# A change to a kernel

A Trainium2 kernel in raw Bass. Each change is traced through the code before it is run; then its result is given, and at the end why.

## The inputs

From the reference program:

~~~python
kernel_name = 'mk_conv_preact_d2_conv_nchw256_r4_45886f'
~~~

The reference program's inputs, by name, type and shape:

~~~text
x: float32 [8, 64, 16, 16]
L0_conv_W_qkv: float32 [256, 64]
L0_conv_b_qkv: float32 [256]
L0_conv_W1: float32 [32, 64]
L0_conv_b1: float32 [32]
L0_conv_W2: float32 [64, 32]
L0_conv_b2: float32 [64]
L0_conv_Wp: float32 [64, 64]
L0_conv_bp: float32 [64]
L1_conv_w_om: float32 [108, 64, 3, 3]
L1_conv_b_om: float32 [108]
L1_conv_w_dcn: float32 [64, 64, 3, 3]
~~~

## The kernel

This version passes the check below. Parts that the changes do not touch are left out, as marked.

~~~python
import concourse.bass as bass
from concourse import mybir
from contextlib import ExitStack
B, C, H, W = 8, 64, 16, 16
HW = H * W
HALVES = 2
J = B // HALVES
P = HALVES * C
N = J * HW
ALL = B * HW
TAPS = 9
PH, PW = H + 2, W + 2
HEADS, HD = 8, 8
SCALE = float(HD) ** -0.5
EPS = 1e-5
GC = 2
DG = 4
CG = C // DG
PAIRS = (TAPS + 1) // 2
OM = 3 * DG * TAPS
ND = DG * TAPS
STACK = 3 * ND
STRIP = 4
STRIPS = H // STRIP
WROWS = P // W
REACH = 2
SHIFTS = 5
FIRST_ROW = -(1 + REACH) - WROWS * (SHIFTS // 2)
SROWS = (STRIPS - 1) * STRIP + 2 + WROWS
TROWS = WROWS * (SHIFTS - 1) + SROWS
BANK = 512
OUTS = ALL // BANK
HF = HW // 2
CHUNKS = 3
TC = TAPS // CHUNKS
CONV = [0, 1, 2, 3]
TAPSTEPS = 6
CENTER = SHIFTS // 2
POOL_TAPS = 3
STEPS = 9
T = B * STEPS
RING = 12
HX = 6
LEAD = 4
BLOCKS = 5 * 3
WGROUPS = J * BLOCKS // 4
BY_POOL = (1, 3, 5, 7)
YW = [2 * HW, 2 * HW, HW]
MSLOT = 3 * BANK + 3 * HW
MASKS = {0: {4: 0, 8: 1}, 1: {0: 2, 2: 3, 4: 4, 8: 5}}
CHUNK, VALS = 6, 3
SEL_Y = {1: 0, 3: 1, 7: 2}
FINAL = 5
def bank_of(b):
    blk, kj = divmod(b, 3)
    ki, dp = divmod(blk, 2)
    return ki, dp, kj, 3 * ki + kj
def relu_count(t, pool):
    return sum((k % STEPS in BY_POOL) == pool for k in range(t + 1))
def seventh(i, m):
    at = i * STEPS + m - 1
    while at >= 0:
        i, m = divmod(at, STEPS)
        if m in SEL_Y and i + 1 < B:
            return "y", 3 * (i + 1) + SEL_Y[m] + 1
        if m == FINAL and i:
            return "f", i
        if m in MASKS[i % 2] and i // 2 + 1 < len(CONV):
            return "m", CHUNK * (i // 2 + 1) + MASKS[i % 2][m] + 1
        at -= 1
    return "y", 3
def bass_local_attention_then_deformable_conv(nc, x, cf, wom, sel16, rows16, out):
    fp32, bf16, fp16 = mybir.dt.float32, mybir.dt.bfloat16, mybir.dt.float16
    i32, u16 = mybir.dt.int32, mybir.dt.uint16
    ALU = mybir.AluOpType
    ACT = mybir.ActivationFunctionType
    AX = mybir.AxisListType
    KEPT = [("gnp", P), ("gnd", P), ("ident", P), ("wfin", PAIRS * C), ("fold", C), ("bias", 8), ("table", SHIFTS)]
    ATTENTION = [("wqkv", 4 * P), ("w1", P), ("w2", P), ("wp", P), ("headsum", 2 * 32)]
    with ExitStack() as ctx:
        def sb(name, shape, dt=fp32):
            return ctx.enter_context(nc.sbuf_tensor(name, shape, dt))
        def sem(name):
            return ctx.enter_context(nc.semaphore(name))
        def views(words, *names):
            out_, at = {}, 0
            for key, n in names:
                out_[key] = words[:, at:at + n]
                at += n
            assert at <= words.shape[1], (at, words.shape)
            return out_
        kept = sb("kept", [P, sum(n for _, n in KEPT)])
        cst = views(kept, *KEPT)
        gnp, gnd, ident, bias, table = (cst[k] for k in ("gnp", "gnd", "ident", "bias", "table"))
        bcast = sb("bcast", [P, (2 * DG + 2 * J) * P], fp16)
        minus_by = sb("minus_by", [P, 2 * DG * P], fp16)
        selx2 = sb("selx2", [STACK + 2, 2 * TAPS * P], bf16)
        sely = sb("s_sely", [STACK + 2, PAIRS * P], bf16)
        selm = sb("s_selm", [STACK + 2, 3 * P + 3 * C], bf16)
        wa = sb("wa", [P, 3 * C])
        wb = sb("wb", [P, 6 * C])
# ... lines 102 to 110 left out
        PAD = J * PH * PW
# ... lines 112 to 126 left out
        ATT = [("pooled", N), ("q", N), ("chans", N), ("hidden", N), ("img", PAD), ("kpad", PAD), ("hsum", J * PH * W),
# ... lines 128 to 132 left out
        xs, masks = v["xs"], v["masks"]
        hx = sb("hx_selx", [P, HX * BANK])
        selx = hx[0:STACK + 2, 0:TAPS * P // 2].bitcast(bf16)
        haty2 = sb("haty", [P, 2 * PAIRS * HW], fp16)
        haty = [haty2[:, k * PAIRS * HW:(k + 1) * PAIRS * HW] for k in range(2)]
        phi, plo = haty2[:, 0:TAPS * HF], haty2[:, TAPS * HF:2 * TAPS * HF]
        disty = sb("disty", [P, 2 * BANK])
        tall = sb("tall", [P, J * TROWS * W])
# ... lines 141 to 144 left out
        ybias = sb("ybias", [P, 1])
        x2seq = sb("x2seq", [C, ALL])
        ps = ctx.enter_context(nc.psum_tensor("ps", [P, 8 * BANK], fp32))
        def bank(i, n=1):
            return ps[:, i * BANK:(i + n) * BANK]
        def images(t, w=HW):
            return t[:, :].rearrange("p (j n) -> p j n", j=J)
        def padded(t):
            return t[:, :].rearrange("p (j r c) -> p j r c", j=J, r=PH)
        def shifted(t, tap):
            return padded(t)[:, :, tap // 3:tap // 3 + H, tap % 3:tap % 3 + W]
        def halfimages(ap, c):
            return grid(ap)[:, 2 * c:2 * c + 2]
        def grid(ap):
            return ap.rearrange("p (j r c) -> p j r c", j=J, r=H)
        def block_diagonal(n):
            return xs[:, n * P:(n + 1) * P]
        def transposed(g, d):
            return bank(g % 4)[0:C].rearrange("p (g d c) -> p g d c", d=2, c=CG)[:, :, d]
        def window_groups(g, d):
            rows = xs[d * C:(d + 1) * C, g * BANK:(g + 1) * BANK]
            return rows.rearrange("p (g d c) -> p g d c", d=2, c=CG)[:, :, d]
        def by_matrix(t, a, dp):
            return t[:, (2 * a + dp) * 2 * P:(2 * a + dp + 1) * 2 * P]
        def mask_columns(t, tap):
            return t[:, tap // 2 * P:(tap // 2 + 1) * P].rearrange("p (d e c) -> p e d c", d=DG, e=2)[:, tap % 2]
        def mask_slice(c, k):
            at = c % 2 * MSLOT
            if k < 3:
                return masks[:, at + k * BANK:at + (k + 1) * BANK]
            return masks[:, at + 3 * BANK + (k - 3) * HW:at + 3 * BANK + (k - 2) * HW]
        def mask_of(i, part):
            c, side_ = divmod(i, 2)
            at = c % 2 * MSLOT
            if part < 2:
                m = masks[:, at:at + 3 * BANK].rearrange("p (k i n) -> p k i n", k=3, i=2)[:, :, side_, part * HF:(part + 1) * HF]
            else:
                m = masks[:, at + 3 * BANK:at + MSLOT].rearrange("p (k i n) -> p k i n", k=3, i=2)[:, :, side_]
            return m.rearrange("p k (s n) -> p s k n", s=2)
        s_x = [sem("s_x0"), sem("s_x1")]
        s_cst, s_wom, s_sel, s_rows = sem("s_cst"), sem("s_wom"), sem("s_sel"), sem("s_rows")
        s_zero = sem("s_zero")
        s_bn = sem("s_bn")
        s_kept, s_bcast, s_byd, s_selxd = sem("s_kept"), sem("s_bcast"), sem("s_byd"), sem("s_selxd")
        s_perm, s_wtap, s_wzero, s_wfin = sem("s_perm"), sem("s_wtap"), sem("s_wzero"), sem("s_wfin")
        s_stats, s_pair, s_eps, s_rstd = sem("s_stats"), sem("s_pair"), sem("s_eps"), sem("s_rstd")
        s_pool, s_qkv, s_ev, s_chans = sem("s_pool"), sem("s_qkv"), sem("s_ev"), sem("s_chans")
# ... lines 192 to 200 left out
        s_stack = {k: [sem(f"s_{k}stack{n}") for n in range(len(CONV))] for k in "xym"}
        s_amaxed = sem("s_amaxed")
        s_amax, s_amaxT, s_choice = sem("s_amax"), sem("s_amaxT"), sem("s_choice")
        s_spread, s_minus, s_xszero = sem("s_spread"), sem("s_minus"), sem("s_xszero")
        s_staged, s_ybias = sem("s_staged"), sem("s_ybias")
        s_tr, s_xsa, s_xsd = sem("s_tr"), sem("s_xsa"), sem("s_xsd")
        s_mb, s_mask = sem("s_mb"), sem("s_mask")
        s_sely, s_absy, s_hiy, s_uy, s_loy = (sem(n) for n in ("s_sely", "s_absy", "s_hiy", "s_uy", "s_loy"))
# ... lines 209 to 213 left out
        PER = {s_selx: T, s_absx: T, s_hxa: relu_count(T - 1, False), s_hxp: relu_count(T - 1, True), s_by: T, s_mult: T,
# ... lines 215 to 217 left out
        def reach(eng, signal, n, it):
            if not isinstance(it, int):
                eng.wait_ge(signal, it * PER[signal] + n)
            elif n > 0:
                eng.wait_ge(signal, n)
        def settled(eng, it):
            if not isinstance(it, int):
                eng.sem_inc(s_settled, 1)
        QKV = [(0, 0), (1, 0), (0, 1), (1, 1), (3, 0), (3, 1), (2, 0), (2, 1)]
        QK = 4
        BORDER = [2, 0, 3, 1] + list(range(4, TAPS))
        PB = [4, 6, 0]
        block = ctx.enter_context(nc.Block())
        @block.sync
        def _(sp):
            for c in range(2):
                sp.dma_start(xin[:, c * BANK:(c + 1) * BANK], x[:, c * BANK:(c + 1) * BANK]).then_inc(s_x[c], 16)
            sp.dma_start(bcast[:, 2 * DG * P:], sel16["bcast"][:, 3 * DG * P:]).then_inc(s_bcast, 16)
            sp.dma_start(womt[:, :], wom).then_inc(s_wom, 16)
            sp.dma_start(selx.bitcast(u16), sel16["selx"]).then_inc(s_selxd, 16)
            by = sel16["bcast"][:, DG * P:3 * DG * P].rearrange("p (g d a q x) -> p g a q d x", g=2, d=2, a=2, q=2)
            for a in range(2):
                for dp in range(2):
                    for half in range(2):
                        dst = by_matrix(bcast, a, dp)[:, half * P:(half + 1) * P].rearrange("p (d x) -> p d x", d=2)
                        sp.dma_start(dst, by[:, dp, a, half]).then_inc(s_byd, 16)
            sp.dma_start(sely[:, :].bitcast(u16), sel16["sely"]).then_inc(s_sel, 16)
            for k in range(3):
                for a in range(2):
                    sp.dma_start(selm[:, k * P + a * C:k * P + (a + 1) * C].bitcast(u16).rearrange("p (d c) -> p d c", d=DG),
                                 mask_columns(sel16["selm"], 3 * a + k)).then_inc(s_sel, 16)
                sp.dma_start(selm[:, 3 * P + k * C:3 * P + (k + 1) * C].bitcast(u16).rearrange("p (d c) -> p d c", d=DG),
                             mask_columns(sel16["selm"], 6 + k)).then_inc(s_sel, 16)
            for k in "xym":
                sp.dma_start(stack[k][STACK:STACK + 2, :].bitcast(u16), rows16["x" if k == "x" else "y"]).then_inc(s_rows, 16)
            sp.wait_ge(s_x2, 2)
            for h in range(HALVES):
                sp.dma_start(x2seq[:, :].rearrange("c (j h n) -> c j h n", j=J, h=HALVES)[:, :, h, :],
                             images(x2)[h * C:(h + 1) * C]).then_inc(s_x2seq, 16)
            for n in CONV:
                sp.wait_ge(s_parts, n + 1)
                for k in "xym":
                    row = "myx".index(k)
                    for i in range(3):
                        sp.dma_start(stack[k][i * ND:(i + 1) * ND, n * BANK:(n + 1) * BANK],
                                     parts[row * ND:(row + 1) * ND, n % 2, i]).then_inc(s_stack[k][n], 16)
            for n, c in enumerate([OUTS - 1] + list(range(OUTS - 1))):
                sp.wait_ge(s_y, n + 1)
                sp.dma_start(out[:, c * BANK:(c + 1) * BANK], x2seq[:, c * BANK:(c + 1) * BANK]).then_inc(s_out, 16)
            sp.wait_ge(s_out, 16 * OUTS)
        @block.gpsimd
        def _(pool):
            nc.gpsimd.memset(img[:, :], 0.0).then_inc(s_zero, 1)
            nc.gpsimd.memset(hsum[:, :], 0.0).then_inc(s_zero, 1)
            nc.gpsimd.memset(minushalf[:, :], -0.5).then_inc(s_zero, 1)
            nc.gpsimd.memset(kpad[:, :], 0.0).then_inc(s_zero, 1)
            nc.gpsimd.memset(vpad[:, :], 0.0).then_inc(s_zero, 1)
            nc.gpsimd.memset(wb[:, :], 0.0).then_inc(s_wzero, 1)
            nc.gpsimd.memset(dup[0], 0.0).then_inc(s_zero, 1)
            nc.gpsimd.memset(dup[1], 0.0).then_inc(s_zero, 1)
            pool.wait_ge(s_zero, 7)
            pool.wait_ge(s_eps, 1)
            nc.gpsimd.tensor_tensor(rstd[:, :], vareps[:, :], minushalf[:, :], ALU.pow).then_inc(s_rstd, 1)
            pool.wait_ge(s_pool, 2)
            nc.gpsimd.memset(tall[:, :], 0.0).then_inc(s_zero, 1)
            for c in range(2):
                pool.wait_ge(s_ev, 2 + 2 * c)
                for t in range(TAPS - POOL_TAPS, TAPS):
                    nc.gpsimd.tensor_tensor(halfimages(prod[:, t * N:(t + 1) * N], c), halfimages(q[:, :], c),
                                            shifted(kpad, t)[:, 2 * c:2 * c + 2], ALU.mult).then_inc(s_prodpool, 1)
            pool.wait_ge(s_byd, 16 * 8)
            nc.gpsimd.tensor_scalar(minus_by[:, :], bcast[:, 0:2 * DG * P], -1.0, None, ALU.mult).then_inc(s_minus, 1)
            pool.wait_ge(s_log, 2 * TAPS)
            pool.wait_ge(s_down, 2)
            nc.gpsimd.memset(xs[:, :], 0.0).then_inc(s_xszero, 1)
            pool.wait_ge(s_ev, 8)
            for t in range(2):
                pool.wait_ge(s_pbcopy, t + 1)
                nc.gpsimd.tensor_tensor(grid(prod[:, t * N:(t + 1) * N]), grid(prod[:, t * N:(t + 1) * N]),
                                        shifted(vpad, t), ALU.mult).then_inc(s_pvpool, 1)
            pool.wait_ge(s_pvpool, 2)
            nc.gpsimd.tensor_tensor(prod[:, 0:N], prod[:, 0:N], prod[:, N:2 * N], ALU.add).then_inc(s_pvpool, 1)
            pool.wait_ge(s_pv, 6)
            nc.gpsimd.tensor_tensor(prod[:, 6 * N:7 * N], prod[:, 6 * N:7 * N], prod[:, 7 * N:8 * N],
                                    ALU.add).then_inc(s_pvpool, 1)
            pool.wait_ge(s_selxd, 16)
            for dp in range(2):
                for d2 in range(2):
                    at = (2 * dp + d2) * W
                    src = selx.rearrange("p (t c) -> p t c", t=TAPS)[:, :, at:at + W]
                    dst = selx2[:, dp * TAPS * P:(dp + 1) * TAPS * P].rearrange(
                        "p (t d r x) -> p t d r x", t=TAPS, d=2, r=4)[:, :, d2]
                    nc.gpsimd.tensor_copy(dst, src.unsqueeze(2).to_broadcast([STACK + 2, TAPS, 4, W])).then_inc(s_spread, 1)
            pool.wait_ge(s_eps, 2)
            nc.gpsimd.tensor_tensor(rstd[:, :], vareps[:, :], minushalf[:, :], ALU.pow).then_inc(s_rstd, 1)
            def low_y(i, e, hats, it):
                k, w = 3 * i + e, YW[e]
                reach(pool, s_hxp, hats, it)
                d = disty[C:P, k % 2 * BANK:k % 2 * BANK + w]
                hi = haty[i % 2][C:P, e * BANK:e * BANK + w]
                reach(pool, s_hiy, k + 1, it)
                settled(pool, it)
                nc.gpsimd.tensor_scalar(d, d, 1.0, 0.0, ALU.min, ALU.max).then_inc(s_uy, 1)
                reach(pool, s_uy, 2 * k + 1, it)
                settled(pool, it)
                nc.gpsimd.tensor_scalar(d, d, -1.0, 1.0, ALU.add, ALU.mult).then_inc(s_uy, 1)
                reach(pool, s_uy, 2 * k + 2, it)
                nc.gpsimd.tensor_tensor(hi, d, hi, ALU.add).then_inc(s_loy, 1)
            def minus_hat_x(t, lows, it):
                reach(pool, s_loy, lows, it)
                h = hx[:, t % HX * BANK:(t % HX + 1) * BANK]
                reach(pool, s_absx, t + 1, it)
                settled(pool, it)
                nc.gpsimd.tensor_scalar(h, h, 1.0, 0.0, ALU.min, ALU.max).then_inc(s_nearx, 1)
                reach(pool, s_nearx, relu_count(t, True), it)
                settled(pool, it)
                nc.gpsimd.tensor_scalar(h, h, -1.0, 1.0, ALU.add, ALU.mult).then_inc(s_hxp, 1)
            def sampling(it):
                for e in range(3):
# ... lines 337 to 359 left out
        def _(act):
# ... lines 361 to 381 left out
            def out_of_qkv(n):
                t, c = QKV[n]
                dst = {0: halfimages(q[:, :], c), 1: shifted(kpad, 4)[:, 2 * c:2 * c + 2],
                       2: shifted(vpad, 4)[:, 2 * c:2 * c + 2], 3: halfimages(chans[:, :], c)}[t]
                act.wait_ge(s_qkv, n + 1)
                nc.scalar.activation(dst, bank(2 * t + c).rearrange("p (j r c) -> p j r c", j=2, r=H), ACT.Identity,
                                     bias=bias[:, t:t + 1], scale=1.0 / TAPS).then_inc(s_ev, 1)
# ... lines 389 to 418 left out
            def offsets(n):
                act.wait_ge(s_conv, n + 1)
                if n >= 2:
                    act.wait_ge(s_amaxed, n - 1)
                o = om[:, n % 2 * BANK:(n % 2 + 1) * BANK]
                nc.scalar.activation(o, bank(4 + n % 2 * 2)[0:OM], ACT.Identity, bias=bias[0:OM, 7:8]).then_inc(s_omraw, 1)
                act.wait_ge(s_omraw, n + 1)
                nc.scalar.activation(o[0:ND], o[0:ND], ACT.Tanh, scale=0.5).then_inc(s_om, 1)
            def window_out(g, it):
                reach(act, s_tr, g + 1, it)
                for d in range(2):
                    ins = nc.scalar.copy(window_groups(g, d), transposed(g, d))
                ins.then_inc(s_xsa, 1)
            def mask_out(c, k, src, it):
                reach(act, s_mb, CHUNK * c + k + 1, it)
                if c >= 2:
                    reach(act, s_vals, VALS * 2 * (c - 1), it)
                nc.scalar.copy(mask_slice(c, k), src[:, 0:BANK if k < 3 else HW]).then_inc(s_mask, 1)
            def distance_y(i, e, it):
                k, w = 3 * i + e, YW[e]
                reach(act, s_sely, k + 1, it)
                reach(act, s_loy, k - 1, it)
                d = disty[:, k % 2 * BANK:k % 2 * BANK + w]
                nc.scalar.activation(d, bank(7)[:, 0:w], ACT.Abs, bias=ybias[:, :]).then_inc(s_absy, 1)
                reach(act, s_absy, k + 1, it)
                reach(act, s_by, STEPS * (i - 1), it)
                nc.scalar.activation(haty[i % 2][:, e * BANK:e * BANK + w], d, ACT.Relu, bias=1.0,
                                     scale=-1.0).then_inc(s_hiy, 1)
            def distance_x(t, it):
                h = hx[:, t % HX * BANK:(t % HX + 1) * BANK]
                reach(act, s_selx, t + 1, it)
                reach(act, s_mult, t - HX + 1, it)
                nc.scalar.activation(h, bank(5), ACT.Abs).then_inc(s_absx, 1)
                if t % STEPS not in BY_POOL:
                    reach(act, s_absx, t + 1, it)
                    nc.scalar.activation(h, h, ACT.Relu, bias=1.0, scale=-1.0).then_inc(s_hxa, 1)
            def sampling(it):
                for t in range(T):
                    i, m = divmod(t, STEPS)
                    if t + LEAD < T:
                        distance_x(t + LEAD, it)
                    if m in SEL_Y and i + 1 < B:
                        distance_y(i + 1, SEL_Y[m], it)
                    if m in MASKS[i % 2] and i // 2 + 1 < len(CONV):
                        mask_out(i // 2 + 1, MASKS[i % 2][m], bank(7), it)
            offsets(0)
            act.wait_ge(s_xszero, 1)
            for g in range(0, 8, 2):
                window_out(g, 0)
            offsets(1)
            for g in range(8, WGROUPS, 2):
                window_out(g, 0)
            offsets(2)
            act.wait_ge(s_ybias, 1)
            act.wait_ge(s_spread, 4)
            distance_y(0, 0, 0)
            distance_x(0, 0)
            distance_y(0, 1, 0)
# ... lines 477 to 486 left out
            with act.If(passes > 1):
                with act.Fori(1, passes) as it:
                    act.wait_ge(s_acc, it * B)
                    for g in range(0, WGROUPS, 2):
                        window_out(g, it)
                    for k in range(CHUNK):
                        mask_out(0, k, bank(k % 4), it)
                    act.wait_ge(s_ybias, it + 1)
                    for e in range(3):
                        distance_y(0, e, it)
                    for t in range(LEAD):
# ... lines 498 to 500 left out
        def _(dve):
            chain = [0]
            def link(ins):
                chain[0] += 1
                ins.then_inc(s_dve, 1)
                dve.wait_ge(s_dve, chain[0])
            def norm_stats(src, j):
                for i in (j, j + 1):
                    nc.vector.bn_stats(halfstat[:, 6 * i:6 * i + 6], src[:, i * HW:(i + 1) * HW]).then_inc(s_bn, 1)
                n = bn[0] = bn[0] + 2
                dve.wait_ge(s_bn, n)
                for i in (j, j + 1):
                    nc.vector.bn_aggr(meanvar[:, 2 * i:2 * i + 2], halfstat[:, 6 * i:6 * i + 6]).then_inc(s_stats, 1)
            def norm(src, n):
                dve.wait_ge(s_pair, n)
                link(nc.vector.tensor_copy(pair[:, :], bank(7)[:, 0:4 * J]))
                gap = pair[:, 2 * J:4 * J].rearrange("p (j s) -> p j s", s=2)[:, :, 0]
                var = pair[:, 0:2 * J].rearrange("p (j s) -> p j s", s=2)[:, :, 1]
                link(nc.vector.tensor_tensor(gap2[:, :], gap, gap, ALU.mult))
                nc.vector.scalar_tensor_tensor(vareps[:, :], gap2[:, :], EPS, var, ALU.add, ALU.add).then_inc(s_eps, 1)
                dve.wait_ge(s_rstd, n)
            def normalise(dst, src, j, rows=slice(0, P)):
                return nc.vector.tensor_scalar(dst, grid(src[:, :])[rows, j], pair[rows, 2 * j:2 * j + 1],
                                               rstd[rows, j:j + 1], ALU.subtract, ALU.mult)
# ... lines 525 to 533 left out
            for c in range(2):
# ... lines 535 to 540 left out
                link(nc.vector.tensor_tensor(po, hs[:, :, 0:H, :], hs[:, :, 1:H + 1, :], ALU.add))
                nc.vector.tensor_tensor(po, po, hs[:, :, 2:H + 2, :], ALU.add).then_inc(s_pool, 1)
            dve.wait_ge(s_kept, 16)
            nc.vector.tensor_scalar(b2half[:, :], bias[:, 5:6], 0.5, None, ALU.mult).then_inc(s_chans, 1)
            for c in range(2):
                dve.wait_ge(s_ev, 2 + 2 * c)
                for t in range(TAPS - POOL_TAPS):
                    nc.vector.tensor_tensor(halfimages(prod[:, t * N:(t + 1) * N], c), halfimages(q[:, :], c),
                                            shifted(kpad, t)[:, 2 * c:2 * c + 2], ALU.mult).then_inc(s_prod, 1)
            dve.wait_ge(s_log, 2 * TAPS)
            logits = ps[:, 0:TAPS * HF].rearrange("p (t n) -> p t n", t=TAPS)
# ... lines 552 to 560 left out
            for k in range(CHUNKS):
                taps = slice(k * TC, (k + 1) * TC)
                nc.vector.tensor_tensor(d3[:, taps], d3[:, taps], den[:, :].unsqueeze(1).to_broadcast([P, TC, HF]),
                                        ALU.mult).then_inc(s_prob, 1)
            for k in range(CHUNKS):
                dve.wait_ge(s_hi, k + 1)
# ... lines 567 to 570 left out
            def pv_sum(a, b, n):
                dve.wait_ge(s_pv, n)
                nc.vector.tensor_tensor(prod[:, a * N:(a + 1) * N], prod[:, a * N:(a + 1) * N],
                                        prod[:, b * N:(b + 1) * N], ALU.add).then_inc(s_pvsum, 1)
# ... lines 575 to 608 left out
            def offset_parts(n):
                dve.wait_ge(s_om, n + 1)
                if n >= 2:
                    for k in "xym":
                        dve.wait_ge(s_stack[k][n - 2], 16 * 3)
                o = om[:, n % 2 * BANK:(n % 2 + 1) * BANK]
                part = [parts[:, n % 2, i] for i in range(3)]
                link(nc.vector.tensor_copy(part[0], o))
                link(nc.vector.tensor_tensor(rest, o, part[0], ALU.subtract))
                link(nc.vector.tensor_copy(part[1], rest))
                nc.vector.tensor_tensor(part[2], rest, part[1], ALU.subtract).then_inc(s_parts, 1)
                nc.vector.tensor_reduce(amax[:, n:n + 1], o, AX.X, ALU.max,
                                        apply_absolute_value=True).then_inc(s_amaxed, 1)
            def window_out(g, it):
                reach(dve, s_tr, g + 1, it)
                for d in range(2):
                    ins = nc.vector.tensor_copy(window_groups(g, d), transposed(g, d))
                ins.then_inc(s_xsd, 1)
# ... lines 627 to 643 left out
            def values(i, part, it):
                reach(dve, s_chunk, CHUNK * i + 2 * part + 2, it)
                if part == 0:
                    reach(dve, s_mask, CHUNK * (i // 2) + 3, it)
                    reach(dve, s_fin, i, it)
                if part == 2:
                    reach(dve, s_mask, CHUNK * (i // 2) + 6, it)
                w = 6 * C
                sums = bank(6 if part == 1 else 4)[:, 0:w].rearrange("p (s k n) -> p s k n", s=2, k=3)
                dst = vals[:, part * w:(part + 1) * w].rearrange("p (s k n) -> p s k n", s=2, k=3)
                nc.vector.tensor_tensor(dst, sums, mask_of(i, part), ALU.mult).then_inc(s_vals, 1)
            def accumulate(i, it):
                reach(dve, s_fin, i + 1, it)
                a = acc[:, i * HW:(i + 1) * HW]
                if isinstance(it, int):
                    nc.vector.tensor_copy(a, bank(7)[:, 0:HW]).then_inc(s_acc, 1)
                else:
                    nc.vector.tensor_tensor(a, bank(7)[:, 0:HW], a, ALU.add).then_inc(s_acc, 1)
            def farthest():
                dve.wait_ge(s_amaxT, 1)
                link(nc.vector.tensor_reduce(far[0:1, 0:1], bank(6)[0:1, 0:OM], AX.X, ALU.max))
                link(nc.vector.tensor_scalar(far[0:1, 1:2], far[0:1, 0:1], float(REACH), float(SHIFTS - 1), ALU.is_gt,
                                             ALU.mult))
                nc.vector.tensor_scalar(choice[0:1, 0:1], far[0:1, 1:2], 1.0, None, ALU.add).then_inc(s_choice, 1)
            def sampling(it):
                for t in range(T):
# ... lines 670 to 681 left out
                values(B - 1, 1, it)
                values(B - 1, 2, it)
                accumulate(B - 1, it)
            nc.vector.tensor_copy(ybias[:, :], table[:, 0:1]).then_inc(s_ybias, 1)
            dve.wait_ge(s_xszero, 1)
            offset_parts(0)
            for g in range(1, 8, 2):
# ... lines 689 to 694 left out
            dve.wait_ge(s_amaxed, len(CONV))
            nc.vector.tensor_reduce(amax[:, len(CONV):], amax[:, 0:len(CONV)], AX.X, ALU.max).then_inc(s_amax, 1)
            sampling(0)
            dve.wait_ge(s_choice, 1)
            passes = dve.value_load(choice[0:1, 0:1], min_val=1, max_val=SHIFTS)
            with dve.If(passes > 1):
                with dve.Fori(1, passes) as it:
                    dve.wait_ge(s_acc, it * B)
                    nc.vector.tensor_copy(ybias[:, :], table[:, bass.ds(nc.s_assert_within(it, 0, SHIFTS - 1), 1)]
                                          ).then_inc(s_ybias, 1)
                    for g in range(1, WGROUPS, 2):
                        window_out(g, it)
# ... lines 707 to 709 left out
            def sums(c, rows):
                return acc[rows, :].rearrange("p (h j n) -> p j h n", h=HALVES, j=J)[:, c]
# ... lines 712 to 719 left out
        def _(pe):
            def pair_stats(n):
                pe.wait_ge(s_stats, n * J)
                nc.tensor.matmul(bank(7)[:, 0:2 * J], gnp, meanvar[:, :], start=True, stop=True)
                nc.tensor.matmul(bank(7)[:, 2 * J:4 * J], gnd, meanvar[:, :], start=True, stop=True).then_inc(s_pair, 1)
            def dense(dst, w, src, c, signal):
                nc.tensor.matmul(bank(dst + c), w, src[:, c * BANK:(c + 1) * BANK], start=True, stop=True).then_inc(signal, 1)
            def keep_warm(products):
                for _ in range(products):
                    nc.tensor.matmul(bank(3), ident, kept[:, 0:BANK], start=True, stop=True)
# ... lines 730 to 737 left out
            def qkv(t, c):
                pe.wait_ge(s_pool, c + 1)
                dense(2 * t, cst["wqkv"][:, t * P:(t + 1) * P], pooled, c, s_qkv)
# ... lines 741 to 743 left out
            def logits(t, c, n):
                if t < TAPS - POOL_TAPS:
                    pe.wait_ge(s_prod, n)
                else:
                    pe.wait_ge(s_prodpool, n)
                for part in range(2):
                    for j in (2 * c, 2 * c + 1):
                        ins = nc.tensor.matmul(ps[32 * j:32 * j + 32, t * HF:(t + 1) * HF],
                                               cst["headsum"][:, 32 * part:32 * part + 32],
                                               prod[:, t * N + j * HW + part * HF:][:, 0:HF], start=(part == 0),
                                               stop=(part == 1), skip_group_check=True)
                ins.then_inc(s_log, 1)
# ... lines 756 to 771 left out
            pe.wait_ge(s_gate, 2)
            pe.wait_ge(s_bcast, 16)
            def pv_total(t, signal, count):
                pe.wait_ge(signal, count)
                for c in range(2):
                    ins = nc.tensor.matmul(bank(2 + c), ident, prod[:, t * N + c * BANK:][:, 0:BANK],
                                           start=(t == 2), stop=(t == 6))
                    if t == 6:
                        ins.then_inc(s_att, 1)
            for pos, t in enumerate(BORDER):
# ... lines 782 to 786 left out
                    else:
                        pe.wait_ge(s_pv, before - 1)
                for i in range(2 * J):
                    c = (2 * DG + i) * P
                    for prob in (phi, plo):
                        ins = nc.tensor.matmul(ps[:, PB[pos % 3] * BANK + i * HF:][:, 0:HF], bcast[:, c:c + P],
                                               prob[:, t * HF:(t + 1) * HF], start=(prob is phi), stop=(prob is plo))
# ... lines 794 to 804 left out
            def convolve(n, k):
                h, j = n // 2, n % 2 * 2
                ky, single = divmod(k, 2)
                if k == 0:
                    if h == 0:
                        pe.wait_ge(s_dup0, n + 1)
                    else:
                        pe.wait_ge(s_dup1, 2)
                    if n >= 2:
                        pe.wait_ge(s_omraw, n - 1)
                ins = nc.tensor.matmul(bank(4 + n % 2 * 2)[0:OM], womt[:, k * OM:(k + 1) * OM],
                                       shifted(dup[h], 3 * ky + 2 * single)[:, j:j + 2], start=(k == 0),
                                       stop=(k == TAPSTEPS - 1))
                if k == TAPSTEPS - 1:
                    ins.then_inc(s_conv, 1)
            def windows(g, src, first_row, it):
                if g >= 4:
                    if g % 2 == 0:
                        reach(pe, s_xsa, (g - 4) // 2 + 1, it)
                    else:
                        reach(pe, s_xsd, (g - 5) // 2 + 1, it)
                settled(pe, it)
                for k in range(4):
                    j, w = divmod(4 * g + k, BLOCKS)
                    row = first_row + w // 3 * STRIP + w % 3
                    ins = nc.tensor.transpose(bank(g % 4)[0:C, k * P:(k + 1) * P],
                                              images(src)[:, j, row * W:(row + STRIP) * W], ident)
                ins.then_inc(s_tr, 1)
            def spread_mask(c, k, dst, it):
                if isinstance(it, int) and k == 0:
                    pe.wait_ge(s_stack["m"][c], 16 * 3)
                src = stack["m"][:, c * BANK:(c + 1) * BANK]
                if k < 3:
                    nc.tensor.matmul(dst, selm[:, k * P:(k + 1) * P], src, start=True, stop=True).then_inc(s_mb, 1)
                    return
                w = selm[:, 3 * P + (k - 3) * C:3 * P + (k - 2) * C]
                for half in range(2):
                    ins = nc.tensor.matmul(dst[half * C:(half + 1) * C, 0:HW], w,
                                           src.rearrange("p (i h n) -> p h i n", i=2, h=2)[:, half], start=True, stop=True)
                ins.then_inc(s_mb, 1)
            def select_y(i, e, it):
                if isinstance(it, int) and e == 0 and i % 2 == 0:
                    pe.wait_ge(s_stack["y"][i // 2], 16 * 3)
                for k in range(YW[e] // HW):
                    p = 2 * e + k
                    ins = nc.tensor.matmul(bank(7)[:, k * HW:(k + 1) * HW], sely[:, p * P:(p + 1) * P],
                                           stack["y"][:, i * HW:(i + 1) * HW], start=True, stop=True)
                ins.then_inc(s_sely, 1)
            def select_x(t, it):
                i, m = divmod(t, STEPS)
                if isinstance(it, int) and t % (2 * STEPS) == 0:
                    pe.wait_ge(s_stack["x"][i // 2], 16 * 3)
                reach(pe, s_absx, t, it)
                for k in range(2):
                    ki, dp, kj, tap = bank_of(2 * m + k)
                    at = (dp * TAPS + tap) * P
                    ins = nc.tensor.matmul(bank(5)[:, k * HW:(k + 1) * HW], selx2[:, at:at + P],
                                           stack["x"][:, i * HW:(i + 1) * HW], start=True, stop=True)
                ins.then_inc(s_selx, 1)
            def spread_y(t, it):
                i, m = divmod(t, STEPS)
                reach(pe, s_mult, t - 1, it)
                if m in (0, 3, 7):
                    reach(pe, s_loy, 3 * i + (0, 3, 7).index(m) + 1, it)
                for k in range(2):
                    ki, dp, kj, tap = bank_of(2 * m + k)
                    p, a = divmod(tap, 2)
                    rows = by_matrix(minus_by if m in BY_POOL else bcast, a, dp)
                    for half in range(2):
                        at = (t % 2 * 2 + k) * BANK + half * HW
                        ins = nc.tensor.matmul(ps[:, at:at + HW], rows[:, half * P:(half + 1) * P],
                                               haty[i % 2][:, p * HW:(p + 1) * HW], start=True, stop=True)
                ins.then_inc(s_by, 1)
            def sampled(i, b, half, s):
                at = (2 * STEPS * i + b) % (2 * RING) * BANK
                return smp[:, at:at + 3 * BANK].rearrange("p (k q s n) -> p q s k n", k=3, q=2, s=STRIPS)[:, half, s]
            def window_of(i, row, ki, dp):
                h, j = divmod(i, J)
                n = j * BLOCKS + row * 3 + ki
                return block_diagonal(n)[:, h * C + dp * 32:h * C + dp * 32 + 32]
# ... lines 885 to 918 left out
                def upper(h, kj, start):
                    return nc.tensor.matmul(out_[h].rearrange("p (s n) -> p s n", s=STRIPS), wa[:, kj * C:(kj + 1) * C],
                                            both[:, kj], start=start, stop=False, skip_group_check=True)
                def below(h, kj, top, stop=False):
                    at = (2 * kj + top) * C
                    return nc.tensor.matmul(out_[h][:, top * HF:(top + 1) * HF].rearrange("p (s n) -> p s n", s=2),
                                            wb[:, at:at + C], lower[:, kj], start=False, stop=stop, skip_group_check=True)
# ... lines 926 to 934 left out
            def bank7_free(i, m, it):
                kind, n = seventh(i, m)
                reach(pe, {"y": s_absy, "f": s_acc, "m": s_mask}[kind], n, it)
# ... lines 938 to 981 left out
                windows(8 + k, tall, WROWS * CENTER, 0)
            windows(WGROUPS - 1, tall, WROWS * CENTER, 0)
            pe.wait_ge(s_rows, 16 * 3)
            pe.wait_ge(s_sel, 16 * 10)
            pe.wait_ge(s_byd, 16 * 8)
            pe.wait_ge(s_spread, 4)
            pe.wait_ge(s_minus, 1)
            select_y(0, 0, 0)
            select_x(0, 0)
            convolve(3, 0)
            pe.wait_ge(s_absy, 1)
            select_y(0, 1, 0)
            select_x(1, 0)
            convolve(3, 1)
            pe.wait_ge(s_absy, 2)
            select_y(0, 2, 0)
            select_x(2, 0)
# ... lines 999 to 1041 left out
def _layout(a):
    import numpy as np
    def diag(w):
        o = np.zeros((HALVES * w.shape[0], HALVES * w.shape[1]), np.float32)
        for h in range(HALVES):
            o[h * w.shape[0]:(h + 1) * w.shape[0], h * w.shape[1]:(h + 1) * w.shape[1]] = w
        return np.pad(o, ((0, P - o.shape[0]), (0, P - o.shape[1])))
    def rows(v):
        v = np.concatenate([v] * HALVES)
        return np.pad(v, (0, P - v.shape[0]))
# ... lines 1052 to 1071 left out
    bias = np.stack([rows(bq[:, t]) for t in range(4)] + [
        rows(a["L0_conv_b1"]), rows(a["L0_conv_b2"]), rows(a["L0_conv_bp"]),
        np.pad(a["L1_conv_b_om"][order], (0, P - OM))], axis=1)
    table = np.tile([-float(WROWS) * (s - CENTER) for s in (2, 0, 1, 3, 4)], (P, 1))
# ... lines 1076 to 1078 left out
    sely, selx, selm = (np.zeros((STACK + 2, n, P), np.float32) for n in (PAIRS, TAPS, PAIRS))
# ... lines 1080 to 1099 left out
    bx, by = np.zeros((P, DG, P)), np.zeros((P, DG, 2, P))
# ... lines 1101 to 1108 left out
    def bf16_bits(v):
        return (v.astype(np.float32).view(np.uint32) >> 16).astype(np.uint16)
# ... lines 1111 to 1119 left out
def kernel(**inputs):
# ... lines 1121 to 1125 left out
    d = {k: nc.dram_tensor("in_" + k, v.shape, mybir.dt.from_np(v.dtype), kind="ExternalInput").ap() for k, v in arrays.items()}
    out = nc.dram_tensor("out", (C, ALL), mybir.dt.float32, kind="ExternalOutput").ap()
# ... lines 1128 to 1134 left out
~~~

## The check

Each version is built for the chip and then run in the instruction-level simulator with its race detector on. The run must end, and the outputs must be finite and agree with the reference within bounds. A version can fail by a data race, a semaphore race, a deadlock, NaN or inf, wrong values, a read of memory that it has not written, or a refusal by the build. The simulator fills memory that was never written with NaN and refuses most reads of bytes that still belong to an earlier tile.

## Change 1, to the kernel above

~~~diff
--- before.py
+++ after.py
@@ -44,7 +44,8 @@
 LEAD = 4
 BLOCKS = 5 * 3
 WGROUPS = J * BLOCKS // 4
-BY_POOL = (1, 3, 5, 7)
+BY_POOL = (1, 2, 5, 7, 8)
+YTILES = 5
 YW = [2 * HW, 2 * HW, HW]
 MSLOT = 3 * BANK + 3 * HW
 MASKS = {0: {4: 0, 8: 1}, 1: {0: 2, 2: 3, 4: 4, 8: 5}}
@@ -92,10 +93,12 @@
         kept = sb("kept", [P, sum(n for _, n in KEPT)])
         cst = views(kept, *KEPT)
         gnp, gnd, ident, bias, table = (cst[k] for k in ("gnp", "gnd", "ident", "bias", "table"))
-        bcast = sb("bcast", [P, (2 * DG + 2 * J) * P], fp16)
-        minus_by = sb("minus_by", [P, 2 * DG * P], fp16)
+        bcast = sb("bcast", [P, 2 * J * P], fp16)
+        same_row = sb("same_row", [P, CG])
+        by_row = {s: sb(f"by_row{s}", [P, 2 * P], fp16) for s in "+-"}
+        low_row = sb("low_row", [P, 1])
         selx2 = sb("selx2", [STACK + 2, 2 * TAPS * P], bf16)
-        sely = sb("s_sely", [STACK + 2, PAIRS * P], bf16)
+        sely2 = sb("sely2", [STACK + 2, YTILES * P], bf16)
         selm = sb("s_selm", [STACK + 2, 3 * P + 3 * C], bf16)
         wa = sb("wa", [P, 3 * C])
         wb = sb("wb", [P, 6 * C])
@@ -133,8 +136,9 @@
         xs, masks = v["xs"], v["masks"]
         hx = sb("hx_selx", [P, HX * BANK])
         selx = hx[0:STACK + 2, 0:TAPS * P // 2].bitcast(bf16)
-        haty2 = sb("haty", [P, 2 * PAIRS * HW], fp16)
-        haty = [haty2[:, k * PAIRS * HW:(k + 1) * PAIRS * HW] for k in range(2)]
+        sely = hx[0:STACK + 2, TAPS * P // 2:(TAPS + PAIRS) * P // 2].bitcast(bf16)
+        haty2 = sb("haty", [P, 2 * YTILES * HW], fp16)
+        haty = [haty2[:, k * YTILES * HW:(k + 1) * YTILES * HW] for k in range(2)]
         phi, plo = haty2[:, 0:TAPS * HF], haty2[:, TAPS * HF:2 * TAPS * HF]
         disty = sb("disty", [P, 2 * BANK])
         tall = sb("tall", [P, J * TROWS * W])
@@ -164,8 +168,6 @@
         def window_groups(g, d):
             rows = xs[d * C:(d + 1) * C, g * BANK:(g + 1) * BANK]
             return rows.rearrange("p (g d c) -> p g d c", d=2, c=CG)[:, :, d]
-        def by_matrix(t, a, dp):
-            return t[:, (2 * a + dp) * 2 * P:(2 * a + dp + 1) * 2 * P]
         def mask_columns(t, tap):
             return t[:, tap // 2 * P:(tap // 2 + 1) * P].rearrange("p (d e c) -> p e d c", d=DG, e=2)[:, tap % 2]
         def mask_slice(c, k):
@@ -185,7 +187,7 @@
         s_cst, s_wom, s_sel, s_rows = sem("s_cst"), sem("s_wom"), sem("s_sel"), sem("s_rows")
         s_zero = sem("s_zero")
         s_bn = sem("s_bn")
-        s_kept, s_bcast, s_byd, s_selxd = sem("s_kept"), sem("s_bcast"), sem("s_byd"), sem("s_selxd")
+        s_kept, s_bcast, s_byrow, s_selxd = sem("s_kept"), sem("s_bcast"), sem("s_byrow"), sem("s_selxd")
         s_perm, s_wtap, s_wzero, s_wfin = sem("s_perm"), sem("s_wtap"), sem("s_wzero"), sem("s_wfin")
         s_stats, s_pair, s_eps, s_rstd = sem("s_stats"), sem("s_pair"), sem("s_eps"), sem("s_rstd")
         s_pool, s_qkv, s_ev, s_chans = sem("s_pool"), sem("s_qkv"), sem("s_ev"), sem("s_chans")
@@ -201,7 +203,7 @@
         s_stack = {k: [sem(f"s_{k}stack{n}") for n in range(len(CONV))] for k in "xym"}
         s_amaxed = sem("s_amaxed")
         s_amax, s_amaxT, s_choice = sem("s_amax"), sem("s_amaxT"), sem("s_choice")
-        s_spread, s_minus, s_xszero = sem("s_spread"), sem("s_minus"), sem("s_xszero")
+        s_spread, s_xszero = sem("s_spread"), sem("s_xszero")
         s_staged, s_ybias = sem("s_staged"), sem("s_ybias")
         s_tr, s_xsa, s_xsd = sem("s_tr"), sem("s_xsa"), sem("s_xsd")
         s_mb, s_mask = sem("s_mb"), sem("s_mask")
@@ -232,16 +234,10 @@
         def _(sp):
             for c in range(2):
                 sp.dma_start(xin[:, c * BANK:(c + 1) * BANK], x[:, c * BANK:(c + 1) * BANK]).then_inc(s_x[c], 16)
-            sp.dma_start(bcast[:, 2 * DG * P:], sel16["bcast"][:, 3 * DG * P:]).then_inc(s_bcast, 16)
+            sp.dma_start(bcast[:, :], sel16["bcast"][:, 3 * DG * P:]).then_inc(s_bcast, 16)
             sp.dma_start(womt[:, :], wom).then_inc(s_wom, 16)
             sp.dma_start(selx.bitcast(u16), sel16["selx"]).then_inc(s_selxd, 16)
-            by = sel16["bcast"][:, DG * P:3 * DG * P].rearrange("p (g d a q x) -> p g a q d x", g=2, d=2, a=2, q=2)
-            for a in range(2):
-                for dp in range(2):
-                    for half in range(2):
-                        dst = by_matrix(bcast, a, dp)[:, half * P:(half + 1) * P].rearrange("p (d x) -> p d x", d=2)
-                        sp.dma_start(dst, by[:, dp, a, half]).then_inc(s_byd, 16)
-            sp.dma_start(sely[:, :].bitcast(u16), sel16["sely"]).then_inc(s_sel, 16)
+            sp.dma_start(sely.bitcast(u16), sel16["sely"]).then_inc(s_selxd, 16)
             for k in range(3):
                 for a in range(2):
                     sp.dma_start(selm[:, k * P + a * C:k * P + (a + 1) * C].bitcast(u16).rearrange("p (d c) -> p d c", d=DG),
@@ -285,8 +281,6 @@
                 for t in range(TAPS - POOL_TAPS, TAPS):
                     nc.gpsimd.tensor_tensor(halfimages(prod[:, t * N:(t + 1) * N], c), halfimages(q[:, :], c),
                                             shifted(kpad, t)[:, 2 * c:2 * c + 2], ALU.mult).then_inc(s_prodpool, 1)
-            pool.wait_ge(s_byd, 16 * 8)
-            nc.gpsimd.tensor_scalar(minus_by[:, :], bcast[:, 0:2 * DG * P], -1.0, None, ALU.mult).then_inc(s_minus, 1)
             pool.wait_ge(s_log, 2 * TAPS)
             pool.wait_ge(s_down, 2)
             nc.gpsimd.memset(xs[:, :], 0.0).then_inc(s_xszero, 1)
@@ -300,7 +294,13 @@
             pool.wait_ge(s_pv, 6)
             nc.gpsimd.tensor_tensor(prod[:, 6 * N:7 * N], prod[:, 6 * N:7 * N], prod[:, 7 * N:8 * N],
                                     ALU.add).then_inc(s_pvpool, 1)
-            pool.wait_ge(s_selxd, 16)
+            pool.wait_ge(s_selxd, 16 * 2)
+            nc.gpsimd.memset(sely2[:, 18 * 32:], 0.0).then_inc(s_spread, 1)
+            for tap in range(TAPS):
+                ki, kj = divmod(tap, 3)
+                src = sely[:, tap // 2 * P + tap % 2 * 32:][:, 0:32].rearrange("p (d c) -> p d c", d=2)
+                dst = sely2[:, ki * 6 * 32:(ki * 6 + 6) * 32].rearrange("p (d k a c) -> p k d a c", d=2, k=3, a=2)[:, kj]
+                nc.gpsimd.tensor_copy(dst, src.unsqueeze(2).to_broadcast([STACK + 2, 2, 2, CG])).then_inc(s_spread, 1)
             for dp in range(2):
                 for d2 in range(2):
                     at = (2 * dp + d2) * W
@@ -313,8 +313,8 @@
             def low_y(i, e, hats, it):
                 k, w = 3 * i + e, YW[e]
                 reach(pool, s_hxp, hats, it)
-                d = disty[C:P, k % 2 * BANK:k % 2 * BANK + w]
-                hi = haty[i % 2][C:P, e * BANK:e * BANK + w]
+                d = disty[:, k % 2 * BANK:k % 2 * BANK + w]
+                hi = haty[i % 2][:, e * BANK:e * BANK + w]
                 reach(pool, s_hiy, k + 1, it)
                 settled(pool, it)
                 nc.gpsimd.tensor_scalar(d, d, 1.0, 0.0, ALU.min, ALU.max).then_inc(s_uy, 1)
@@ -439,10 +439,13 @@
                 reach(act, s_sely, k + 1, it)
                 reach(act, s_loy, k - 1, it)
                 d = disty[:, k % 2 * BANK:k % 2 * BANK + w]
-                nc.scalar.activation(d, bank(7)[:, 0:w], ACT.Abs, bias=ybias[:, :]).then_inc(s_absy, 1)
+                if isinstance(it, int):
+                    nc.scalar.activation(d, bank(7)[:, 0:w], ACT.Abs).then_inc(s_absy, 1)
+                else:
+                    nc.scalar.activation(d, bank(7)[:, 0:w], ACT.Abs, bias=ybias[:, :]).then_inc(s_absy, 1)
                 reach(act, s_absy, k + 1, it)
                 reach(act, s_by, STEPS * (i - 1), it)
-                nc.scalar.activation(haty[i % 2][:, e * BANK:e * BANK + w], d, ACT.Relu, bias=1.0,
+                nc.scalar.activation(haty[i % 2][:, e * BANK:e * BANK + w], d, ACT.Relu, bias=low_row[:, :],
                                      scale=-1.0).then_inc(s_hiy, 1)
             def distance_x(t, it):
                 h = hx[:, t % HX * BANK:(t % HX + 1) * BANK]
@@ -469,8 +472,8 @@
             for g in range(8, WGROUPS, 2):
                 window_out(g, 0)
             offsets(2)
-            act.wait_ge(s_ybias, 1)
-            act.wait_ge(s_spread, 4)
+            act.wait_ge(s_spread, 5 + TAPS)
+            act.wait_ge(s_byrow, 5)
             distance_y(0, 0, 0)
             distance_x(0, 0)
             distance_y(0, 1, 0)
@@ -491,7 +494,7 @@
                         window_out(g, it)
                     for k in range(CHUNK):
                         mask_out(0, k, bank(k % 4), it)
-                    act.wait_ge(s_ybias, it + 1)
+                    act.wait_ge(s_ybias, it)
                     for e in range(3):
                         distance_y(0, e, it)
                     for t in range(LEAD):
@@ -541,6 +544,14 @@
                 link(nc.vector.tensor_tensor(po, hs[:, :, 0:H, :], hs[:, :, 1:H + 1, :], ALU.add))
                 nc.vector.tensor_tensor(po, po, hs[:, :, 2:H + 2, :], ALU.add).then_inc(s_pool, 1)
             dve.wait_ge(s_kept, 16)
+            link(nc.vector.tensor_reduce(same_row[:, :], ident.rearrange("p (k c) -> p c k", c=CG), AX.X, ALU.add))
+            for sign, by in ((1.0, by_row["+"]), (-1.0, by_row["-"])):
+                for half in range(2):
+                    src = same_row[:, :].rearrange("p (d q r) -> p d q r", d=2, q=2)[:, :, half]
+                    nc.vector.tensor_scalar(by[:, half * P:(half + 1) * P].rearrange("p (d r x) -> p d r x", d=2, r=4),
+                                            src.unsqueeze(3).to_broadcast([P, 2, 4, W]), sign, None, ALU.mult).then_inc(s_byrow, 1)
+            low = ident.rearrange("p (k a c) -> p a k c", k=4, a=2)[:, 1]
+            nc.vector.tensor_reduce(low_row[:, :], low, AX.XY, ALU.add).then_inc(s_byrow, 1)
             nc.vector.tensor_scalar(b2half[:, :], bias[:, 5:6], 0.5, None, ALU.mult).then_inc(s_chans, 1)
             for c in range(2):
                 dve.wait_ge(s_ev, 2 + 2 * c)
@@ -682,7 +693,6 @@
                 values(B - 1, 1, it)
                 values(B - 1, 2, it)
                 accumulate(B - 1, it)
-            nc.vector.tensor_copy(ybias[:, :], table[:, 0:1]).then_inc(s_ybias, 1)
             dve.wait_ge(s_xszero, 1)
             offset_parts(0)
             for g in range(1, 8, 2):
@@ -787,7 +797,7 @@
                     else:
                         pe.wait_ge(s_pv, before - 1)
                 for i in range(2 * J):
-                    c = (2 * DG + i) * P
+                    c = i * P
                     for prob in (phi, plo):
                         ins = nc.tensor.matmul(ps[:, PB[pos % 3] * BANK + i * HF:][:, 0:HF], bcast[:, c:c + P],
                                                prob[:, t * HF:(t + 1) * HF], start=(prob is phi), stop=(prob is plo))
@@ -846,8 +856,8 @@
                 if isinstance(it, int) and e == 0 and i % 2 == 0:
                     pe.wait_ge(s_stack["y"][i // 2], 16 * 3)
                 for k in range(YW[e] // HW):
-                    p = 2 * e + k
-                    ins = nc.tensor.matmul(bank(7)[:, k * HW:(k + 1) * HW], sely[:, p * P:(p + 1) * P],
+                    tile = 2 * e + k
+                    ins = nc.tensor.matmul(bank(7)[:, k * HW:(k + 1) * HW], sely2[:, tile * P:(tile + 1) * P],
                                            stack["y"][:, i * HW:(i + 1) * HW], start=True, stop=True)
                 ins.then_inc(s_sely, 1)
             def select_x(t, it):
@@ -864,16 +874,16 @@
             def spread_y(t, it):
                 i, m = divmod(t, STEPS)
                 reach(pe, s_mult, t - 1, it)
-                if m in (0, 3, 7):
-                    reach(pe, s_loy, 3 * i + (0, 3, 7).index(m) + 1, it)
-                for k in range(2):
-                    ki, dp, kj, tap = bank_of(2 * m + k)
-                    p, a = divmod(tap, 2)
-                    rows = by_matrix(minus_by if m in BY_POOL else bcast, a, dp)
-                    for half in range(2):
+                if m in (0, 4, 8):
+                    reach(pe, s_loy, 3 * i + m // 4 + 1, it)
+                by = by_row["+" if m in BY_POOL else "-"]
+                for half in range(2):
+                    for k in range(2):
+                        tile, row = divmod(2 * m + k, 4)
+                        rows = slice(row * 32, (row + 1) * 32)
                         at = (t % 2 * 2 + k) * BANK + half * HW
-                        ins = nc.tensor.matmul(ps[:, at:at + HW], rows[:, half * P:(half + 1) * P],
-                                               haty[i % 2][:, p * HW:(p + 1) * HW], start=True, stop=True)
+                        ins = nc.tensor.matmul(ps[:, at:at + HW], by[rows, half * P:(half + 1) * P],
+                                               haty[i % 2][rows, tile * HW:(tile + 1) * HW], start=True, stop=True)
                 ins.then_inc(s_by, 1)
             def sampled(i, b, half, s):
                 at = (2 * STEPS * i + b) % (2 * RING) * BANK
@@ -982,10 +992,9 @@
                 windows(8 + k, tall, WROWS * CENTER, 0)
             windows(WGROUPS - 1, tall, WROWS * CENTER, 0)
             pe.wait_ge(s_rows, 16 * 3)
-            pe.wait_ge(s_sel, 16 * 10)
-            pe.wait_ge(s_byd, 16 * 8)
-            pe.wait_ge(s_spread, 4)
-            pe.wait_ge(s_minus, 1)
+            pe.wait_ge(s_sel, 16 * 9)
+            pe.wait_ge(s_spread, 5 + TAPS)
+            pe.wait_ge(s_byrow, 4)
             select_y(0, 0, 0)
             select_x(0, 0)
             convolve(3, 0)
~~~

### Trace

1. The hunks in order:
   - `BY_POOL` goes from 4 to 5 members; `YTILES = 5` is new.
   - `bcast` shrinks; `minus_by` goes; `same_row`, `by_row`, `low_row` and `sely2` arrive.
   - `sely` becomes a view of `hx`; `haty2` is sized by `YTILES`.
   - `by_matrix`, `s_byd` and `s_minus` go; `s_byrow` arrives.
   - SP: eight DMAs go, and `sely` now increments `s_selxd`.
   - Pool: the `minus_by` product goes; a memset and nine copies fill `sely2`; `low_y` covers all partitions.
   - ACT: no bias on pass 0, Relu bias is `low_row`, start waits change, loop wait becomes `s_ybias >= it`.
   - DVE: builds `same_row`, `by_row`, `low_row`; the first `ybias` copy goes.
   - PE: `bcast` offset, `sely2` tiles, 32-row products in `spread_y`, start waits.

2. Sizes. `haty2` had 2*5*256 columns, since PAIRS = 10//2 = 5, and still has. `phi`/`plo` end at 2304 <= 2560. `bcast` and `minus_by` lose 4 KiB per partition; `by_row` adds 1 KiB and the rest is small. SBUF use falls. `bcast[:, :]` is 2*4*128 = 1024 columns, the old width of `bcast[:, 2 * DG * P:]`, and `c = i * P` follows the new origin.

3. Does the `sely` view overlap `selx`? `selx` holds words 0..575 of `hx`, `sely` 576..895, which is 640 bf16 and matches 5*128. `hx` has 3072 words. The first printed overwrite is `distance_x` on ACT, behind `act.wait_ge(s_spread, 5 + TAPS)`. Increments: 1 memset + 9 copies + 4 old copies = 14 = 5 + 9. Pool reads after `s_selxd >= 32`, the full total of two DMAs. That wait closes the landing and the 14 closes the overwrite.

4. `s_sel` now gets 3*(2+1) = 9 DMAs, and PE waits 16*9. Closed.

5. Is `sely2` filled completely? For tap (ki, kj), `dst` lies in columns ki*192..+192, viewed (d2, k3, a2, c16), so it fills chunks ki*6 + d*3 + kj, both a halves. `bank_of(b)` gives b = 6ki + 3dp + kj, the same index. All 18 chunks are written; the memset covers columns 576..639. The source is [110,2,16] broadcast to [110,2,2,16], equal to `dst`. The source columns `tap // 2 * P + tap % 2 * 32` assume that the first 64 columns of a pair are (tap parity, group, 8 rows). `_layout` is left out there, so that order cannot be confirmed. The old code's C:P low half agrees with the 64 split.

6. DVE setup. `same_row` sums ident over k, giving 1 where p % 16 == c. `link` waits before it is read. Its 16 columns as (d2, q2, r4), with half chosen, give [P,2,4], broadcast over W = 16 into (d, r, x) of 128 columns. `selx2` uses the same (d r x) order. `low_row` reduces 4*16 columns where a = 1, so it is 1 for (p//16) % 2 == 1, which is the a = 1 half of each 32-row chunk. `s_kept` is waited before all of it. Outputs are fp32 or fp16 in SBUF, legal for the engine.

7. `s_byrow`: four `by_row` writes, then `low_row`. PE waits 4, ACT waits 5. Could the fifth increment stand in for one of the four? All come from one DVE queue, which the Trainium skill (TensorE and PSUM pages) states is strict FIFO. Closed.

8. Values and sign. After Abs, a = 0 rows get relu(0 - d) = 0, a = 1 rows get h = fp16(relu(1 - d)). `low_y` makes d = clip(d) - 1 = -hat and adds: a = 0 holds -fp16(hat), a = 1 holds fp16(hat) - hat. The column sum in `spread_y` is -hat. With `by_row["-"]` this is +hat, with "+" it is -hat. "+" is used for `m in BY_POOL`, where `minus_hat_x` also leaves -hat, so the product is positive. Unused rows 64..127 of tile 4 are finite and not read: m = 8 takes rows 0 and 1.

9. Does `spread_y` wait for the right tile? The tile is m//2. m = 0..3 use tiles 0,1 (e = 0), m = 4..7 tiles 2,3 (e = 1), m = 8 tile 4 (e = 2). Waits at m = 0,4,8 are 3i+1, 3i+2, 3i+3. For i = 3: 10, 11, 12, matching k = 3i+e, count k+1. `low_y` for image i+1 follows selections at steps 1, 3, 7 of image i, before these are needed.

10. Row tiles. Can two 32-row products of different row tiles write one PSUM bank at once? The Trainium skill's PSUM page makes that a collision. For t = 0: half 0 k 0 goes to bank 0 rows 0..31; half 0 k 1 to bank 1 rows 32..63; half 1 k 0 to bank 0 rows 0..31; half 1 k 1 to bank 1 rows 32..63. Each bank meets only one row tile. t = 1 uses banks 2,3 with rows 64..127; t = 2 returns to banks 0,1 with rows 0..63 after `reach(pe, s_mult, 1)`. At an image change, m = 8 (rows 0..63) is followed by m = 0 (rows 0..63) in the other bank pair, and the next m = 1 has rows 64..127 in the bank pair of m = 8, behind `s_mult >= t - 1`, so those products are finished and consumed. Start partitions 0/32/64/96 match the tile positions that the TensorE page allows. `s_by` sits on the last product, and products complete in order.

11. `haty`/`disty` reuse. ACT rewrites `haty[i % 2]` after `s_by >= 9*(i-1)`, meaning all products of image i-2. `disty` is rewritten after `s_loy >= k-1`. Pool's wider write to partitions 0..63 follows `s_hiy >= k+1`, and PE reads behind `s_loy`. Closed for both halves.

12. The removed initial `ybias`. The first table entry is -8*(2-2) = 0, so no bias on pass 0 is equal. On pass it = 1, DVE makes its first increment and ACT waits 1; it = 4 gives 4. The removed ACT wait also ordered ACT behind DVE, but `offsets(2)` waits `s_amaxed >= 1`, later in DVE order. PE's attention reads of `phi`/`plo` precede the `s_conv` that ACT waits on.

13. `BY_POOL` with five members: `distance_x` skips Relu there, and `PER` and `minus_hat_x` count by `relu_count`. The loops that pass `hats` and `lows`, and `multiply`, are left out. Printed ACT waits (`s_mult >= t-5`, `s_loy >= k-1`) form no cycle with the printed PE waits.

14. Weighing: no printed line gives a fault. The riskiest new access is the 32-row products sharing banks; the loop order with one row tile per bank and `reach(pe, s_mult, t - 1, it)` close it. Remaining doubt lies in the unseen `sely` column order and Pool's sampling order. The forecast is a pass.

Verdict before the run: it passes the check (chance of passing: 77 in 100).

### Result

The version passed the check. It also gave the right result on a Trainium2 chip.

## Why change 1 passed

A near version read memory that it had not written, or went out of bounds:

~~~text
RuntimeError: Attempt to read data for sbuf tensor sely2 (id: 13) accessed memory that's partially uninitialized
~~~

From that version to this one:

~~~diff
--- before.py
+++ after.py
@@ -296,4 +296,5 @@
                                     ALU.add).then_inc(s_pvpool, 1)
             pool.wait_ge(s_selxd, 16 * 2)
+            nc.gpsimd.memset(sely2[:, 18 * 32:], 0.0).then_inc(s_spread, 1)
             for tap in range(TAPS):
                 ki, kj = divmod(tap, 3)
@@ -472,5 +473,5 @@
                 window_out(g, 0)
             offsets(2)
-            act.wait_ge(s_spread, 4 + TAPS)
+            act.wait_ge(s_spread, 5 + TAPS)
             act.wait_ge(s_byrow, 5)
             distance_y(0, 0, 0)
@@ -993,5 +994,5 @@
             pe.wait_ge(s_rows, 16 * 3)
             pe.wait_ge(s_sel, 16 * 9)
-            pe.wait_ge(s_spread, 4 + TAPS)
+            pe.wait_ge(s_spread, 5 + TAPS)
             pe.wait_ge(s_byrow, 4)
             select_y(0, 0, 0)
~~~

The weak spot is the tail of `sely2`. It has `YTILES * P` = 640 columns, but the nine tap copies fill only 9 × 64 = 576, that is 18 chunks of 32. `select_y` with `e` = 2 has `YW[2] // HW` = 1, so `tile` = 4, and the product takes `sely2[:, tile * P:(tile + 1) * P]`, columns 512 to 639, as its weights. Columns 576 to 639 hold no tap.

`nc.gpsimd.memset(sely2[:, 18 * 32:], 0.0).then_inc(s_spread, 1)` writes exactly those 64 columns. With 1 memset, 9 copies and 4 `selx2` copies, `s_spread` ends at 14. PE waits for `5 + TAPS` = 14 before `select_y(0, 0, 0)`, so every writer has completed.

The near version differs by this memset and by both waits at `4 + TAPS` = 13. Its message names `sely2` as "partially uninitialized". The reader is likely the tile 4 product, since the message names no instruction.

The rule comes from the check's statement and the message: a matmul's read of never-written weight bytes is refused, even where the resulting rows are unused. `spread_y` takes only rows 0 to 63 of tile 4 (`2 * m + k` = 16 and 17).

The trace in hindsight. The forecast was right. Step 5 decided it: the copies fill 18 chunks and "the memset covers columns 576..639"; step 3 adds the count, 1 + 9 + 4 = 14. Step 8 notes that the extra rows of tile 4 are unused, yet no step says that `select_y` still loads their weight columns, and step 14 ranks the 32-row products as riskier.



Step 5 left the column order of `sely` to `_layout`; step 12 placed the attention reads before the convolutions through partly unprinted PE order; step 13 left out the Pool loop and `multiply`. The pass settles the `sely` order by correct values, and shows neither a race nor a deadlock in the unseen loops. The chip result was also right.

To carry over. When a table is rebuilt on chip by small copies instead of one DMA, count the columns written against the full width that each matmul loads as weights, padding of the last tile included, and recount the semaphore total that its readers wait for.
